# Segment-sum phase: one-hot construction moved from the Vector engine to GpSimd, with tile-relative destinations prepared on the Scalar engine

A Trainium2 kernel in raw Bass, reviewed for correctness before it was run.

## The reference

~~~python
import numpy as np
import jax
import jax.numpy as jnp
def _softmax(x, axis=-1):
    return jax.nn.softmax(x, axis=axis)
def _gelu(x):
    return jax.nn.gelu(x, approximate=True)
def _silu(x):
    return jax.nn.silu(x)
def _sigmoid(x):
    return jax.nn.sigmoid(x)
def _layernorm(x, axis=-1, eps=1e-05):
    m = jnp.mean(x, axis=axis, keepdims=True)
    v = jnp.var(x, axis=axis, keepdims=True)
    return (x - m) / jnp.sqrt(v + eps)
def _scatter_add(tgt, idx, src, axis=0):
    return tgt.at[idx].add(src)
def _segment_sum(src, seg, n):
    return jax.ops.segment_sum(src, seg, n)
kernel_name = 'mk_gps_d1_gnn_r8_869160'
def setup_inputs(seed: int=0):
    np.random.seed(seed)
    _w = jnp.asarray
    def _rec_inputs():
        import jax
        import jax.numpy as jnp
        _gk = jax.random.key(seed)
        x = -8.776e-05 + 1 * jax.random.normal(jax.random.fold_in(_gk, 1), (6250, 256), jnp.float32)
        src = jax.random.randint(jax.random.fold_in(_gk, 2), (100000,), 0, 6250, jnp.int32)
        dst = jnp.minimum((6250 * jax.random.uniform(jax.random.fold_in(_gk, 3), (100000,)) ** 2.0).astype(jnp.int32), 49999)
        _o = jnp.argsort(dst, stable=True)
        src = src[_o]
        dst = dst[_o]
        edge_attr_64 = 0.000279952 + 1.00013 * jax.random.normal(jax.random.fold_in(_gk, 11), (100000, 64), jnp.float32)
        return (x, src, dst, edge_attr_64)
    x, src, dst, edge_attr_64 = _rec_inputs()
    def _L0_gnn_setup():
        import jax, jax.numpy as jnp
        import numpy as np
        N, E = (2500, 40000)
        IN_CH, EDGE_DIM = (256, 64)
        HEADS, OUT_CH = (8, 32)
        HC = HEADS * OUT_CH
        key = jax.random.key(seed)
        ks = jax.random.split(key, 12)
        s_in = 1.0 / np.sqrt(IN_CH)
        s_e = 1.0 / np.sqrt(EDGE_DIM)
        return {'x': jax.random.normal(ks[0], (N, IN_CH), dtype=jnp.float32), 'edge_index': jax.random.randint(ks[1], (2, E), 0, N, dtype=jnp.int64), 'edge_attr': jax.random.normal(ks[2], (E, EDGE_DIM), dtype=jnp.float32), 'Wq': jax.random.uniform(ks[3], (HC, IN_CH), jnp.float32, -s_in, s_in), 'bq': jnp.zeros((HC,), jnp.float32), 'Wk': jax.random.uniform(ks[4], (HC, IN_CH), jnp.float32, -s_in, s_in), 'bk': jnp.zeros((HC,), jnp.float32), 'Wv': jax.random.uniform(ks[5], (HC, IN_CH), jnp.float32, -s_in, s_in), 'bv': jnp.zeros((HC,), jnp.float32), 'We': jax.random.uniform(ks[6], (HC, EDGE_DIM), jnp.float32, -s_e, s_e), 'Wskip': jax.random.uniform(ks[7], (HC, IN_CH), jnp.float32, -s_in, s_in), 'bskip': jnp.zeros((HC,), jnp.float32)}
    _L0_gnn_all = _L0_gnn_setup()
    _L0_gnn_in = {k: v for k, v in _L0_gnn_all.items() if k in ('Wq', 'bq', 'Wk', 'bk', 'Wv', 'bv', 'We', 'Wskip', 'bskip')}
    del _L0_gnn_all
    def _L0_mix_setup():
        import jax, jax.numpy as jnp
        import numpy as np
        D_MODEL = 256
        NHEAD = 8
        D_HEAD = D_MODEL // NHEAD
        DIM_FF = 1024
        B, L = (4, 2048)
        LN_EPS = 1e-05
        def _layernorm(x, g, b):
            mu = jnp.mean(x, axis=-1, keepdims=True)
            var = jnp.mean((x - mu) ** 2, axis=-1, keepdims=True)
            return (x - mu) * jax.lax.rsqrt(var + LN_EPS) * g + b
        def _phi(x):
            return jnp.where(x > 0, x + 1.0, jnp.exp(x))
        key = jax.random.key(seed)
        ks = jax.random.split(key, 16)
        s_in = 1.0 / np.sqrt(D_MODEL)
        s_ff = 1.0 / np.sqrt(DIM_FF)
        inp = {'x': jax.random.normal(ks[0], (B, L, D_MODEL), dtype=jnp.float32), 'Wq': jax.random.normal(ks[1], (D_MODEL, D_MODEL), dtype=jnp.float32) * s_in, 'bq': jnp.zeros((D_MODEL,), jnp.float32), 'Wk': jax.random.normal(ks[2], (D_MODEL, D_MODEL), dtype=jnp.float32) * s_in, 'bk': jnp.zeros((D_MODEL,), jnp.float32), 'Wv': jax.random.normal(ks[3], (D_MODEL, D_MODEL), dtype=jnp.float32) * s_in, 'bv': jnp.zeros((D_MODEL,), jnp.float32), 'Wo': jax.random.normal(ks[4], (D_MODEL, D_MODEL), dtype=jnp.float32) * s_in, 'bo': jnp.zeros((D_MODEL,), jnp.float32), 'W1': jax.random.normal(ks[5], (D_MODEL, DIM_FF), dtype=jnp.float32) * s_in, 'b1': jnp.zeros((DIM_FF,), jnp.float32), 'W2': jax.random.normal(ks[6], (DIM_FF, D_MODEL), dtype=jnp.float32) * s_ff, 'b2': jnp.zeros((D_MODEL,), jnp.float32), 'ln1_g': jnp.ones((D_MODEL,), jnp.float32), 'ln1_b': jnp.zeros((D_MODEL,), jnp.float32), 'ln2_g': jnp.ones((D_MODEL,), jnp.float32), 'ln2_b': jnp.zeros((D_MODEL,), jnp.float32)}
        return inp
    _L0_mix_all = _L0_mix_setup()
    _L0_mix_in = {k: v for k, v in _L0_mix_all.items() if k in ('Wq', 'bq', 'Wk', 'bk', 'Wv', 'bv', 'Wo', 'bo', 'W1', 'b1', 'W2', 'b2', 'ln1_g', 'ln1_b', 'ln2_g', 'ln2_b')}
    del _L0_mix_all
    def _L0_ffn_setup():
        import jax, jax.numpy as jnp
        import numpy as np
        BN_EPS = 0.001
        def _bn(h, g, b, m, v):
            return g * (h - m) * jax.lax.rsqrt(v + BN_EPS) + b
        key = jax.random.key(seed)
        ks = jax.random.split(key, 8)
        B, F, Df = (256, 64, 256)
        E, H, D = (8, 256, 256)
        s1 = 1.0 / np.sqrt(Df)
        s2 = 1.0 / np.sqrt(H)
        return {'x': jax.random.normal(ks[0], (B, F, Df), jnp.float32), 'Wr': jax.random.normal(ks[1], (Df, E), jnp.float32) * s1, 'br': jnp.zeros((E,), jnp.float32), 'W1': jax.random.normal(ks[2], (E, Df, H), jnp.float32) * s1, 'b1': jnp.zeros((E, H), jnp.float32), 'g1': jnp.ones((E, H), jnp.float32), 'be1': jnp.zeros((E, H), jnp.float32), 'm1': jnp.zeros((E, H), jnp.float32), 'v1': jnp.ones((E, H), jnp.float32), 'W2': jax.random.normal(ks[3], (E, H, H), jnp.float32) * s2, 'b2': jnp.zeros((E, H), jnp.float32), 'g2': jnp.ones((E, H), jnp.float32), 'be2': jnp.zeros((E, H), jnp.float32), 'm2': jnp.zeros((E, H), jnp.float32), 'v2': jnp.ones((E, H), jnp.float32), 'Wo': jax.random.normal(ks[4], (E, H, D), jnp.float32) * s2, 'bo': jnp.zeros((E, D), jnp.float32)}
    _L0_ffn_all = _L0_ffn_setup()
    _L0_ffn_in = {k: v for k, v in _L0_ffn_all.items() if k in ('Wr', 'br', 'W1', 'b1', 'g1', 'be1', 'm1', 'v1', 'W2', 'b2', 'g2', 'be2', 'm2', 'v2', 'Wo', 'bo')}
    del _L0_ffn_all
    return {'x': x, 'src': src, 'dst': dst, 'edge_attr_64': edge_attr_64, 'L0_gnn_Wq': _L0_gnn_in['Wq'], 'L0_gnn_bq': _L0_gnn_in['bq'], 'L0_gnn_Wk': _L0_gnn_in['Wk'], 'L0_gnn_bk': _L0_gnn_in['bk'], 'L0_gnn_Wv': _L0_gnn_in['Wv'], 'L0_gnn_bv': _L0_gnn_in['bv'], 'L0_gnn_We': _L0_gnn_in['We'], 'L0_gnn_Wskip': _L0_gnn_in['Wskip'], 'L0_gnn_bskip': _L0_gnn_in['bskip'], 'L0_mix_Wq': _L0_mix_in['Wq'], 'L0_mix_bq': _L0_mix_in['bq'], 'L0_mix_Wk': _L0_mix_in['Wk'], 'L0_mix_bk': _L0_mix_in['bk'], 'L0_mix_Wv': _L0_mix_in['Wv'], 'L0_mix_bv': _L0_mix_in['bv'], 'L0_mix_Wo': _L0_mix_in['Wo'], 'L0_mix_bo': _L0_mix_in['bo'], 'L0_mix_W1': _L0_mix_in['W1'], 'L0_mix_b1': _L0_mix_in['b1'], 'L0_mix_W2': _L0_mix_in['W2'], 'L0_mix_b2': _L0_mix_in['b2'], 'L0_mix_ln1_g': _L0_mix_in['ln1_g'], 'L0_mix_ln1_b': _L0_mix_in['ln1_b'], 'L0_mix_ln2_g': _L0_mix_in['ln2_g'], 'L0_mix_ln2_b': _L0_mix_in['ln2_b'], 'L0_ffn_Wr': _L0_ffn_in['Wr'], 'L0_ffn_br': _L0_ffn_in['br'], 'L0_ffn_W1': _L0_ffn_in['W1'], 'L0_ffn_b1': _L0_ffn_in['b1'], 'L0_ffn_g1': _L0_ffn_in['g1'], 'L0_ffn_be1': _L0_ffn_in['be1'], 'L0_ffn_m1': _L0_ffn_in['m1'], 'L0_ffn_v1': _L0_ffn_in['v1'], 'L0_ffn_W2': _L0_ffn_in['W2'], 'L0_ffn_b2': _L0_ffn_in['b2'], 'L0_ffn_g2': _L0_ffn_in['g2'], 'L0_ffn_be2': _L0_ffn_in['be2'], 'L0_ffn_m2': _L0_ffn_in['m2'], 'L0_ffn_v2': _L0_ffn_in['v2'], 'L0_ffn_Wo': _L0_ffn_in['Wo'], 'L0_ffn_bo': _L0_ffn_in['bo']}
def reference(x, src, dst, edge_attr_64, L0_gnn_Wq, L0_gnn_bq, L0_gnn_Wk, L0_gnn_bk, L0_gnn_Wv, L0_gnn_bv, L0_gnn_We, L0_gnn_Wskip, L0_gnn_bskip, L0_mix_Wq, L0_mix_bq, L0_mix_Wk, L0_mix_bk, L0_mix_Wv, L0_mix_bv, L0_mix_Wo, L0_mix_bo, L0_mix_W1, L0_mix_b1, L0_mix_W2, L0_mix_b2, L0_mix_ln1_g, L0_mix_ln1_b, L0_mix_ln2_g, L0_mix_ln2_b, L0_ffn_Wr, L0_ffn_br, L0_ffn_W1, L0_ffn_b1, L0_ffn_g1, L0_ffn_be1, L0_ffn_m1, L0_ffn_v1, L0_ffn_W2, L0_ffn_b2, L0_ffn_g2, L0_ffn_be2, L0_ffn_m2, L0_ffn_v2, L0_ffn_Wo, L0_ffn_bo):
    import jax
    import jax.numpy as jnp
    def _L0_gnn_ref(x, edge_index, edge_attr, Wq, bq, Wk, bk, Wv, bv, We, Wskip, bskip):
        import jax, jax.numpy as jnp
        import numpy as np
        N, E = (2500, 40000)
        IN_CH, EDGE_DIM = (256, 64)
        HEADS, OUT_CH = (8, 32)
        HC = HEADS * OUT_CH
        n = x.shape[0]
        src, dst = (edge_index[0], edge_index[1])
        q = (x @ Wq.T + bq).reshape(n, HEADS, OUT_CH)
        k = (x @ Wk.T + bk).reshape(n, HEADS, OUT_CH)
        v = (x @ Wv.T + bv).reshape(n, HEADS, OUT_CH)
        e = (edge_attr @ We.T).reshape(-1, HEADS, OUT_CH)
        k_e = k[src] + e
        v_e = v[src] + e
        alpha = jnp.einsum('ehc,ehc->eh', q[dst], k_e) / jnp.sqrt(jnp.float32(OUT_CH))
        m = jax.ops.segment_max(alpha, dst, num_segments=n)
        m = jnp.where(jnp.isfinite(m), m, 0.0)
        p = jnp.exp(alpha - m[dst])
        s = jax.ops.segment_sum(p, dst, num_segments=n)
        w = p / (s[dst] + 1e-16)
        out = jax.ops.segment_sum(v_e * w[:, :, None], dst, num_segments=n)
        out = out.reshape(n, HC) + (x @ Wskip.T + bskip)
        return out
    def _L0_mix_ref(x, Wq, bq, Wk, bk, Wv, bv, Wo, bo, W1, b1, W2, b2, ln1_g, ln1_b, ln2_g, ln2_b):
        import jax, jax.numpy as jnp
        import numpy as np
        D_MODEL = 256
        NHEAD = 8
        D_HEAD = D_MODEL // NHEAD
        DIM_FF = 1024
        B, L = (4, 2048)
        LN_EPS = 1e-05
        def _layernorm(x, g, b):
            mu = jnp.mean(x, axis=-1, keepdims=True)
            var = jnp.mean((x - mu) ** 2, axis=-1, keepdims=True)
            return (x - mu) * jax.lax.rsqrt(var + LN_EPS) * g + b
        def _phi(x):
            return jnp.where(x > 0, x + 1.0, jnp.exp(x))
        Bq, Lq, _ = x.shape
        q = (x @ Wq + bq).reshape(Bq, Lq, NHEAD, D_HEAD)
        k = (x @ Wk + bk).reshape(Bq, Lq, NHEAD, D_HEAD)
        v = (x @ Wv + bv).reshape(Bq, Lq, NHEAD, D_HEAD)
        q_phi = _phi(q)
        k_phi = _phi(k)
        kv = jnp.einsum('blhd,blhe->bhde', k_phi, v)
        k_sum = k_phi.sum(axis=1)
        z = 1.0 / (jnp.einsum('blhd,bhd->blh', q_phi, k_sum) + 1e-06)
        out = jnp.einsum('blhd,bhde,blh->blhe', q_phi, kv, z)
        out = out.reshape(Bq, Lq, D_MODEL) @ Wo + bo
        x = _layernorm(x + out, ln1_g, ln1_b)
        ff = jax.nn.relu(x @ W1 + b1) @ W2 + b2
        x = _layernorm(x + ff, ln2_g, ln2_b)
        return x
    def _L0_ffn_ref(x, Wr, br, W1, b1, g1, be1, m1, v1, W2, b2, g2, be2, m2, v2, Wo, bo):
        import jax, jax.numpy as jnp
        import numpy as np
        BN_EPS = 0.001
        def _bn(h, g, b, m, v):
            return g * (h - m) * jax.lax.rsqrt(v + BN_EPS) + b
        feat = jnp.mean(x, axis=0)
        w = jax.nn.softmax(feat @ Wr + br, axis=-1)
        h = jnp.einsum('bfd,edh->bfeh', x, W1) + b1
        h = jax.nn.relu(_bn(h, g1, be1, m1, v1))
        h = jnp.einsum('bfeh,ehk->bfek', h, W2) + b2
        h = jax.nn.relu(_bn(h, g2, be2, m2, v2))
        y = jnp.einsum('bfeh,ehd->bfed', h, Wo) + bo
        return jnp.einsum('bfed,fe->bfd', y, w)
    edge_index = jnp.stack([src, dst])
    xn = _layernorm(x, axis=-1)
    x = x + _L0_gnn_ref(xn, edge_index, edge_attr_64, L0_gnn_Wq, L0_gnn_bq, L0_gnn_Wk, L0_gnn_bk, L0_gnn_Wv, L0_gnn_bv, L0_gnn_We, L0_gnn_Wskip, L0_gnn_bskip) + _L0_mix_ref(xn[None], L0_mix_Wq, L0_mix_bq, L0_mix_Wk, L0_mix_bk, L0_mix_Wv, L0_mix_bv, L0_mix_Wo, L0_mix_bo, L0_mix_W1, L0_mix_b1, L0_mix_W2, L0_mix_b2, L0_mix_ln1_g, L0_mix_ln1_b, L0_mix_ln2_g, L0_mix_ln2_b)[0]
    x = x + _L0_ffn_ref(_layernorm(x, axis=-1)[None], L0_ffn_Wr, L0_ffn_br, L0_ffn_W1, L0_ffn_b1, L0_ffn_g1, L0_ffn_be1, L0_ffn_m1, L0_ffn_v1, L0_ffn_W2, L0_ffn_b2, L0_ffn_g2, L0_ffn_be2, L0_ffn_m2, L0_ffn_v2, L0_ffn_Wo, L0_ffn_bo)[0]
    return x
_drawn_inputs = setup_inputs
def setup_inputs(seed=0):
    import zlib
    import numpy as np
    out = dict(_drawn_inputs(seed))
    spreads = {'L0_gnn_bq': (0.0, 0.753),
     'L0_gnn_bk': (0.0, 0.8),
     'L0_gnn_bv': (0.0, 0.1),
     'L0_gnn_bskip': (0.0, 0.1),
     'L0_mix_bq': (0.0, 0.8),
     'L0_mix_bk': (0.0, 0.8),
     'L0_mix_bv': (0.0, 0.1),
     'L0_mix_bo': (0.0, 0.1),
     'L0_mix_b1': (0.0, 0.275),
     'L0_mix_b2': (0.0, 0.1),
     'L0_mix_ln1_g': (1.0, 0.2),
     'L0_mix_ln1_b': (0.0, 0.1),
     'L0_mix_ln2_g': (1.0, 0.2),
     'L0_mix_ln2_b': (0.0, 0.1),
     'L0_ffn_br': (0.0, 0.459),
     'L0_ffn_b1': (0.0, 0.636),
     'L0_ffn_g1': (1.0, 0.6),
     'L0_ffn_be1': (0.0, 0.656),
     'L0_ffn_m1': (0.0, 0.638),
     'L0_ffn_v1': (1.0, 0.6),
     'L0_ffn_b2': (0.0, 0.457),
     'L0_ffn_g2': (1.0, 0.587),
     'L0_ffn_be2': (0.0, 0.484),
     'L0_ffn_m2': (0.0, 0.469),
     'L0_ffn_v2': (1.0, 0.6),
     'L0_ffn_bo': (0.0, 0.34)}
    factors = {'L0_mix_Wq': 8.0, 'L0_mix_Wk': 8.0, 'L0_mix_Wv': 8.0}
    for name, (base, spread) in spreads.items():
        noise = np.random.default_rng([zlib.crc32(name.encode()), seed]).standard_normal(out[name].shape)
        drawn = base * np.exp(spread * noise) if base else spread * noise
        out[name] = jnp.asarray(drawn.astype(out[name].dtype))
    for name, factor in factors.items():
        out[name] = (out[name] * factor).astype(out[name].dtype)
    return out
~~~

## The kernel before

This version passed the check below.

Parts that the change does not touch are left out, as marked.

~~~python
from contextlib import ExitStack
import numpy as np
import concourse.bass as bass
from concourse import mybir
F32 = mybir.dt.float32
I32 = mybir.dt.int32
F32R = mybir.dt.float32r
ALU = mybir.AluOpType
ACT = mybir.ActivationFunctionType
AX = mybir.AxisListType.X
N, E_, D, ED = 6250, 100000, 256, 64
H, C = 8, 32
T = 125
NT, ET = N // T, E_ // T
BN = 2 * T
NB = N // BN
FF = 1024
NX = 8
LN_EPS, BN_EPS, Z_EPS, S_EPS = 1e-5, 1e-3, 1e-6, 1e-16
EP, E2 = ET // 2, 2 * T
SB = 18
STEPS = NB * SB
SU = 6
SI = STEPS // SU
assert STEPS >= EP + NT - 1 and SB % SU == 0
RK, R, RA, RP = 6, 6, 3, 6
CH = 16
CE = E_ // CH
CT = ET // CH
RW = H + 2
PV = D + H
LAGQ = 5
LAGP = 2
LAGV = 6
LAG = 2
KV = 128 + H // 2
CUTS = (slice(0, 112), slice(112, T))
WALK = STEPS + LAGQ + SU
BIG = 1.0e30
SCALE = float(C) ** -0.5
R_GNN, R_MKV, R_BO, R_B2, R_G1, R_E1, R_G2, R_E2, R_BR = 0, 1024, 1536, 1792, 2048, 2304, 2560, 2816, 3072
ROWS = 3080
C_BQ, C_B1, C_G1, C_E1, C_FF = 0, 2, 10, 12, 14
COLS = C_FF + 10 * 16
# ... lines 45 to 58 left out
def build(nc, a, out):
    ctx = ExitStack()
    with ctx:
        def sb(name, shape, dt=F32):
            return ctx.enter_context(nc.sbuf_tensor(name, shape, dt))
        def sem(name):
            return ctx.enter_context(nc.semaphore(name))
        def dram(name, shape, dt=F32):
            return nc.dram_tensor(name, shape, dt).ap()
# ... lines 68 to 74 left out
        with early:
            weights = early.enter_context(nc.sbuf_tensor("weights", [128, 12288], F32))
            region_r = early.enter_context(nc.sbuf_tensor("region_r", [128, ET * (RW + 2) + ROWS], F32))
            region_s = early.enter_context(nc.sbuf_tensor("region_s", [128, 11240], F32))
# ... lines 79 to 124 left out
        used = [0]
        def carve(start, *shape, parts=128):
            size = int(np.prod(shape))
            if start is not None:
# ... lines 129 to 141 left out
        xsix = weights[0:T, 12014 + 4 * NT:12014 + 4 * NT + 60].rearrange("p (t k) -> p t k", t=10)
        xn = carve(0, 2, D, parts=T)
        xnt = carve(None, 2, 2, T)
        kv = carve(None, 2, 2 * D, parts=T)
        xnb = carve(None, 2, D, parts=T)
        skp = carve(None, 2, D, parts=T)
        kt = carve(None, 2, D, parts=T)
        krelu = carve(None, 2, D, parts=T)
        kexp = carve(None, 2, D, parts=T)
        kphi = carve(None, 2, D, parts=T)
        vone = carve(None, 2, 2, 129, parts=T)
        zero = carve(None, 129)
        assert used[0] <= 8200
        mxt = carve(0, 2, 2, BN)
        mres = carve(None, 2, D, parts=T)
        mq, mqe, mqp = (carve(None, 2, BN) for _ in range(3))
        mat = carve(None, 2, BN)
        mx1 = carve(None, 2, D, parts=T)
        mx1t = carve(None, 2, BN)
        mh = carve(None, 8, BN)
        my = carve(None, 2, 2, D, parts=T)
        mout = rows[:, R_MKV:R_BO].rearrange("p (t d) -> p t d", t=2)
        mx2 = carve(None, 2, D, parts=T)
        rec_tail = rec[:, :, :].rearrange("p e m -> p (e m)")[:, ET * H:ET * RW]
        mxn = rec_tail[:, 0:4 * D].rearrange("p (u t d) -> p u t d", u=2, t=2)
        matn = rec_tail[:, 4 * D:6 * D].rearrange("p (t d) -> p t d", t=2)
        mden = rec_tail[:, 6 * D:6 * D + 4 * H].rearrange("p (o t h) -> p o t h", o=2, t=2)
        assert used[0] <= 8200
        wf, wl = region_s[0:SI, 8200:8200 + EP], region_s[0:SI, 8600:8600 + EP]
        wz, wi = region_s[0:SI, 9000:9000 + EP].bitcast(I32), region_s[0:SI, 9400:9400 + EP].bitcast(I32)
        walk_k = sb("walk_k", [SI, 2 * SU], I32)
        dstb = carve(8200, RA, E2, parts=T).bitcast(I32)
        jb_all = carve(None, STEPS, parts=T)
        jneg = carve(None, STEPS, parts=T)
        walk = carve(None, 3, WALK, parts=1).bitcast(I32)
        q_all = x_all
        tail = weights[:, 8192:12288]
        kg_a = tail[0:T, 0:3 * 4 * D].rearrange("p (r w d) -> p r w d", r=3, w=2)
        kg_b = rows[:, 0:4 * D].rearrange("p (w d) -> p w d", w=2)
        kg = [kg_a[:, r] for r in range(3)] + [kg_b] + [kv_more[:, r] for r in range(2)]
        att_b = weights[0:ED, 0:RP * E2].rearrange("p (r t) -> p r t", r=RP)
        hott = tail[0:T, 3072:3072 + RA * E2].rearrange("p (r n) -> p r n", r=RA)
        scores = rec[:, :, :].rearrange("p e m -> p (e m)")[:, 0:ET * H]
        sc_a = region_x[:, 0:CE]
        sc_m = region_x[:, CE:2 * CE + 1]
        sc_f = region_s[:, 0:CE]
        CUT = 3072
        sc_d = [weights[:, 0:CUT].bitcast(I32), weights[:, 8192:8192 + CE - CUT + 1].bitcast(I32)]
        acc = region_x[0:T, :].rearrange("p (t f) -> p t f", t=NT)
        vg = carve(0, R, 2, D, parts=T)
        pv = carve(None, R, 2, D + H + 1, parts=T)
        hot = carve(None, RA, 2, T, parts=T)
        assert used[0] <= 8200
        fres = carve(12 * 2 * BN, 2, 2, D, parts=T)
        fgn = fxn = carve(None, 2, D, parts=T)
        fx2 = carve(None, 2, 2, D, parts=T)
        fxh, fxl = (parts_x[:, i] for i in range(2))
        fh = carve(None, 2, 2, BN)
        fh1h, fh1l, fh2h, fh2l = (parts_h[:, i] for i in range(4))
        fw = carve(None, 2, 2, NX, parts=T)
        fwt = carve(None, 2, BN, parts=NX)
        fyb = carve(None, 2, 2, D, parts=T)
        psum = ctx.enter_context(nc.psum_tensor("psum", [128, 8, 512], F32))
        c_a, c_b, c_ff, c_walk = sem("const_a"), sem("const_b"), sem("const_ff"), sem("const_walk")
        dve_o, act_o, pool_o = sem("dve_order"), sem("act_order"), sem("pool_order")
        bn_ready = sem("bn_ready")
        x_in = [sem(f"x_in{i}") for i in range(5)]
        a_stored = [sem(f"a_stored{u}") for u in range(2)]
        xn_ready, xn_turned, xnt_ready, xnb_ready = sem("xn_ready"), sem("xn_turned"), sem("xnt_ready"), sem("xnb_ready")
        sq_done, kv_done, mkv_done, sq_read, gnn_out = sem("sq_done"), sem("kv_done"), sem("mkv_done"), sem("sq_read"), sem("gnn_out")
        kt_ready, kexp_ready, kphi_ready, state_done = sem("kt_ready"), sem("kexp_ready"), sem("kphi_ready"), sem("state_done")
        wa_up, wa_low, xnt_low = sem("wa_up"), sem("wa_low"), sem("xnt_low")
        zero_ready, state_ready, skip_row_ready = sem("zero_ready"), sem("state_ready"), sem("skip_row_ready")
        m_in = [sem(f"m_in{u}") for u in range(2)]
        m_xn_in = [sem(f"m_xn_in{u}") for u in range(2)]
        m_q, m_exp, m_phi = sem("m_q"), sem("m_exp"), sem("m_phi")
        m_nd, m_an, m_att, m_at, m_o, m_x1 = sem("m_nd"), sem("m_an"), sem("m_att"), sem("m_at"), sem("m_o"), sem("m_x1")
        m_t, m_tc, m_h, m_hr, m_y, m_outr = sem("m_t"), sem("m_tc"), sem("m_h"), sem("m_hr"), sem("m_y"), sem("m_outr")
        m_stored, m_y_read, m_res_in = sem("m_stored"), sem("m_y_read"), sem("m_res_in")
        gather_go = sem("gather_go")
        gathered = [sem(f"gathered{r}") for r in range(RK)]
        att_in = [sem(f"att_in{r}") for r in range(RP)]
        dstb_in = [sem(f"dstb_in{r}") for r in range(RA)]
        jneg_ready = sem("jneg_ready")
        e_done, idx_ready, kv_added, hott_ready, q_done, mult_done, red_done, score_done = (
# ... lines 227 to 236 left out
        ve_stored = [sem(f"ve_stored{r}") for r in range(RK)]
        meta_ready = sem("meta_ready")
        v_in = [sem(f"v_in{r}") for r in range(R)]
        hot_ready, pv_ready, sum_done, acc_done = sem("hot_ready"), sem("pv_ready"), sem("sum_done"), sem("acc_done")
        f_in = [sem(f"f_in{u}") for u in range(2)]
        f_xn, f_t, f_tc, f_lg, f_sm, f_ex, f_w = sem("f_xn"), sem("f_t"), sem("f_tc"), sem("f_lg"), sem("f_sm"), sem("f_ex"), sem("f_w")
# ... lines 243 to 247 left out
        CONST_A, CONST_B = 16 * 6, 16 * 8
        block = ctx.enter_context(nc.Block())
        def node_rows(t_expr, k=1):
            return bass.ds(t_expr * T, k * T)
        def tile_pair(ref, place):
            return ref[:, bass.ds(place, 2, CH), :]
        def before(b, e, d):
# ... lines 255 to 257 left out
        def store_mix(eng, b):
            eng.wait_ge(m_outr, b + 1)
            eng.dma_start(res_d[bass.ds(b * BN, BN), :].rearrange("(t p) d -> p t d", p=T), mout[:, :, :]).then_inc(m_stored, 16)
        def twice(eng, n, body, order=()):
            body(0, 0)
# ... lines 263 to 275 left out
        def _(sp):
# ... lines 277 to 294 left out
            with nc.allow_non_contiguous_dma(reason="one row to every partition"):
                sp.dma_start(jb_all, jb_d.rearrange("i s -> (i s)").partition_broadcast(T)).then_inc(walk_in, 16)
            def store_rows(tab, t, rows_of, u):
                for cut in CUTS:
                    sp.dma_start(tab[bass.ds(t * T + cut.start, cut.stop - cut.start), :], rows_of[cut]).then_inc(a_stored[u], 16)
            def store_a(t, u):
                sp.wait_ge(xnt_ready, t + 1)
# ... lines 302 to 313 left out
            sp.dma_start(we[:, :], a["w_e"]).then_inc(c_b, 16)
            sp.dma_start(iota[:, :], a["iota"]).then_inc(c_b, 16)
            sp.dma_start(wr[:, :, :], a["w_r"].rearrange("(c p) n -> p c n", p=128)).then_inc(c_b, 16)
            sp.dma_start(bo_e[:, :], a["bo_e"]).then_inc(c_b, 16)
# ... lines 318 to 320 left out
            def load_mix(b, u):
                wait(sp, m_x1, b - 1)
                sp.dma_start(mxt[:, u], xnt_d[:, :, bass.ds(b * BN, BN)].rearrange("c p n -> p c n")).then_inc(m_in[u], 16)
            def load_xn(b, u):
                wait(sp, m_x1, b - 1)
                sp.dma_start(mxn[:, u], xn_d[bass.ds(b * BN, BN), :].rearrange("(t p) d -> p t d", p=T)).then_inc(m_xn_in[u], 16)
            def load_skip(b):
                wait(sp, m_outr, b)
                sp.dma_start(mres[:, :, :], skip_d[bass.ds(b * BN, BN), :].rearrange("(t p) d -> p t d", p=T)).then_inc(m_res_in, 16)
            dst_all = a["dst"]
            sp.wait_ge(walk_in, 64)
            regs = [sp.alloc_register(f"sp_pair{s}") for s in range(SU)]
            def load_dst(k, ra, reg):
                i = sp.snap(reg, min_val=0, max_val=EP - 1)
                wait(sp, hott_ready, k - RA + 1)
                sp.dma_start(dstb[:, ra, :], dst_all[bass.ds(i * E2, E2)].partition_broadcast(T)).then_inc(dstb_in[ra], 16)
            def store_ve(k, s):
                sp.wait_ge(kv_added, k + 1)
# ... lines 339 to 342 left out
            def b_body(b, u):
                for s in range(SB):
# ... lines 345 to 350 left out
                    wait(sp, e_done, k - RP + 1)
                    sp.dma_start(att_b[:, s % RP, :], a["attr_t"][:, bass.ds(i * E2, E2)]).then_inc(att_in[s % RP], 16)
                    load_dst(k, ra, regs[s % SU])
                    if s == 1 and not (isinstance(b, int) and b < 2):
# ... lines 355 to 368 left out
            with nc.allow_non_contiguous_dma(reason="replicates dst over the heads"):
                for c in range(CH):
                    for piece, cut in zip(sc_d, (slice(0, CUT), slice(CUT - 1, CE))):
                        sp.dma_start(piece[c * H:(c + 1) * H, :],
                                     dst_flat[c:c + 1, cut].broadcast_to((H, cut.stop - cut.start))).then_inc(dst_in, 16)
                store_mix(sp, NB - 2)
                load_skip(NB - 1)
# ... lines 376 to 389 left out
            sp.wait_ge(exped, 1)
            def d_body(it):
                for s in range(SU):
                    k = it * SU + s
                    wait(sp, pv_ready, k - R + 1)
                    for cut in CUTS:
                        sp.dma_start(vg[cut, s], ve_d[bass.ds(k, 1), cut].rearrange("o p w d -> p (o w) d")).then_inc(v_in[s], 16)
            d_body(0)
            with sp.Fori(1, SI) as it:
                d_body(it)
            sp.wait_ge(acc_done, STEPS)
            def load_res(b, u):
                if not (isinstance(b, int) and b < 2):
                    sp.wait_ge(f_xn, b - 1)
                sp.dma_start(fres[:, u], res_d[bass.ds(b * BN, BN), :].rearrange("(t p) d -> p t d", p=T)).then_inc(f_in[u], 16)
            def store_out(b, u):
                sp.wait_ge(f_outr, b + 1)
                sp.dma_start(out[bass.ds(b * BN, BN), :].rearrange("(t p) d -> p t d", p=T), fyb[:, u]).then_inc(f_stored[u], 16)
            load_res(0, 0)
            load_res(1, 1)
# ... lines 410 to 413 left out
            e_body(1, 1)
            with sp.Fori(1, (NB - 2) // 2) as it:
                e_body(it * 2, 0)
                e_body(it * 2 + 1, 1)
# ... lines 418 to 421 left out
            sp.wait_ge(f_stored[1], 16 * (NB // 2))
        @block.gpsimd
        def _(pool):
            pool.dma_start(wz[:, :], a["dst_last"].broadcast_to((SI, EP))).then_inc(last_in, 16)
            nc.gpsimd.iota(wi[:, :], [[T, EP]], base=0, channel_multiplier=0).then_inc(walk_steps, 1)
            nc.gpsimd.iota(walk_k[:, 0:SU], [[T, SU]], base=0, channel_multiplier=T * SU).then_inc(walk_steps, 1)
            nc.gpsimd.iota(walk_k[:, SU:2 * SU], [[1, SU]], base=0, channel_multiplier=SU).then_inc(walk_steps, 1)
            nc.gpsimd.iota(node_i[:, :], [[0, 1]], base=0, channel_multiplier=1).then_inc(walk_steps, 1)
            pool.dma_start(src_t[:, :], a["src_t"]).then_inc(c_walk, 16)
            pool.dma_start(dst_t[:, :], a["dst_t"]).then_inc(c_walk, 16)
            pool.wait_ge(skip_row_ready, 1)
            def a_body(t, u):
                pool.wait_ge(xn_ready, t + 1)
                if not (isinstance(t, int) and t < 2):
                    pool.wait_ge(a_stored[u], (t - u) * 56)
                nc.gpsimd.tensor_tensor(xnb[:, u, :], xn[:, u, :], rows[:, R_BO:R_BO + D], ALU.add)
                x_t = x_all[:, bass.ds(t, 1), :].rearrange("p o d -> p (o d)")
                nc.gpsimd.tensor_tensor(x_t, x_t, skip_row, ALU.add).then_inc(xnb_ready, 1)
            twice(pool, NT, a_body)
            for u in range(2):
                pool.wait_ge(a_stored[u], 16 * 7 * (NT // 2))
            def b_body(b):
                for s in range(SB):
                    k, r = b * SB + s, s % RK
                    pool.wait_ge(idx_ready, k + 1)
                    wait(pool, ve_stored[r], (b * (SB // RK) + s // RK) * 32)
                    pool.sem_inc(gather_go, 1)
                    for w in range(2):
                        nc.gpsimd.indirect_dma_start(
                            kg[r][:, w, :], None, kv_tab, bass.IndirectOffsetOnAxis(idx[:, r, w:w + 1], 0)
                        ).then_inc(gathered[r], 16)
            b_body(0)
            with pool.Fori(1, NB) as b:
                b_body(b)
            pool.wait_ge(back, CT)
            nc.gpsimd.memset(acc[:, NT // 2:NT, :], 0.0).then_inc(acc_zero, 1)
        @block.tensor
        def _(pe):
            mm, tr = nc.tensor.matmul, nc.tensor.transpose
            pe.wait_ge(c_a, CONST_A)
            pe.wait_ge(zero_ready, 1)
            for c in range(2):
                mm(psum[:, 6 + c, 0:129], zero[:, 0:128], zero[:, :], start=True, stop=False)
            def mm3(to, lhs, rhs, start, stop):
                mm(to, lhs[0], rhs[0], start=start, stop=False)
                mm(to, lhs[0], rhs[1], start=False, stop=False)
                return mm(to, lhs[1], rhs[0], start=False, stop=stop)
            def turn(t, u):
                pe.wait_ge(xn_ready, t + 1)
                wait(pe, xnt_ready, t - 1)
                for c in range(2):
                    last = tr(psum[:, u, c * T:(c + 1) * T], xn[:, u, c * 128:(c + 1) * 128], ident[0:T, 0:T])
                last.then_inc(xn_turned, 1)
            def state(t, u):
                pe.wait_ge(kphi_ready, t + 1)
                for c in range(2):
                    last = mm(psum[:, 6 + c, 0:129], kphi[:, u, c * 128:(c + 1) * 128], vone[:, u, c, :],
                              start=False, stop=False)
                last.then_inc(state_done, 1)
            def a_body(t, u, first=False, last_tile=False):
                pe.wait_ge(xnt_low, t + 1)
                for half, (read, done) in enumerate(((sq_read, sq_done), (gnn_out, kv_done))):
                    wait(pe, read, t)
                    if first:
                        pe.wait_ge(wa_low, half + 1)
                    for c in range(2):
                        last = mm3(psum[0:T, 2 + half, :], [x[:, u, c, :] for x in (xnt_h, xnt_l)],
# ... lines 489 to 503 left out
            a_body(1, 1)
            with pe.Fori(1, NT // 2 - 1) as it:
                a_body(it * 2, 0)
                a_body(it * 2 + 1, 1)
# ... lines 508 to 627 left out
            def sums(k, s):
                pe.wait_ge(hot_ready, k + 1)
                pe.wait_ge(pv_ready, k + 1)
                bank = psum[0:T, 4 + s % 2, 0:PV]
                wait(pe, acc_done, k - 1)
                for w in range(2):
                    last = mm(bank, hot[:, s % RA, w, :], pv[:, s, w, 0:PV], start=(w == 0), stop=(w == 1))
                last.then_inc(sum_done, 1)
            def d_body(it):
                for s in range(SU):
                    sums(it * SU + s, s)
# ... lines 639 to 729 left out
        def _(act):
            copy, fn = nc.scalar.copy, nc.scalar.activation
            order = Order(act, act_o)
            def a_body(t, u):
# ... lines 734 to 737 left out
                copy(xnt[:, u].rearrange("p c n -> p (c n)"), psum[:, u, 0:2 * T])
                copy(xnt_h[:, u].rearrange("p c n -> p (c n)"), psum[:, u, 0:2 * T]).then_inc(xnt_ready, 1)
                if not (isinstance(t, int) and t == 0):
                    phi_k(t - 1, 1 - u)
            def phi_k(t, u):
                act.wait_ge(kt_ready, t + 1)
                wait(act, kphi_ready, t - 1)
                fn(krelu[:, u, :], kt[:, u, :], ACT.Relu)
                fn(kexp[:, u, :], kt[:, u, :], ACT.Exp).then_inc(kexp_ready, 1)
            act.wait_ge(c_a, CONST_A)
            for half in range(2):
                cut = slice(half * 512, (half + 1) * 512)
                copy(wcat_p[0][:, :, cut], wcat[:, :, cut]).then_inc(wa_up, 1)
            copy(wmkv_p[0], wmkv).then_inc(wa_up, 1)
            twice(act, NT, a_body)
            phi_k(NT - 1, 1)
# ... lines 754 to 760 left out
            def start_edges(k, s, reg):
                i = act.snap(reg, min_val=0, max_val=EP - 1)
                wait(act, red_done, k - RK + 1)
                copy(idx[:, s % RK, :], src_t[:, bass.ds(i * 2, 2)]).then_inc(idx_ready, 1)
            def one_hot(k, s, turn_of):
                act.wait_ge(dstb_in[s % RA], turn_of * 16)
                wait(act, q_done, k - RA + 1)
                order(fn(hott[:, s % RA, :], dstb[:, s % RA, :], ACT.Abs, bias=jneg[:, bass.ds(k, 1)]))
                fn(hott[:, s % RA, :], hott[:, s % RA, :], ACT.Relu, bias=1.0, scale=-1.0).then_inc(hott_ready, 1)
            def mix(b, g):
                if g == "phi":
                    act.wait_ge(m_q, b + 1)
                    for c in range(2):
                        fn(mq[:, c, :], psum[:, 7, c * BN:(c + 1) * BN], ACT.Relu, bias=cols[:, C_BQ + c:C_BQ + c + 1])
                        last = fn(mqe[:, c, :], psum[:, 7, c * BN:(c + 1) * BN], ACT.Exp, bias=cols[:, C_BQ + c:C_BQ + c + 1])
                    last.then_inc(m_exp, 1)
                elif g == "turn":
                    act.wait_ge(m_att, b + 1)
                    copy(mat[:, :, :].rearrange("p c n -> p (c n)"), psum[:, 4, 0:2 * BN]).then_inc(m_at, 1)
                elif g == "turn1":
                    act.wait_ge(m_t, b + 1)
                    for c in range(2):
                        last = fn(mx1t[:, c, :], psum[:, 4, c * BN:(c + 1) * BN], ACT.Identity,
                                  scale=cols[:, C_G1 + c:C_G1 + c + 1], bias=cols[:, C_E1 + c:C_E1 + c + 1])
                    last.then_inc(m_tc, 1)
                else:
                    pair = g
                    act.wait_ge(m_h, b * 4 + pair + 1)
                    for o in range(2):
                        n = 2 * pair + o
                        last = fn(mh[:, n, :], psum[:, 5 + pair % 2, o * BN:(o + 1) * BN], ACT.Relu,
                                  bias=cols[:, C_B1 + n:C_B1 + n + 1])
                    last.then_inc(m_hr, 1)
            mix_at, late_at = {0: "phi", 8: "turn"}, {0: "turn1", 4: 0, 6: 1, 8: 2, 10: 3}
            def b_body(b, u):
                for s in range(SB):
                    k = b * SB + s
                    if s % SU == 0:
                        act.load(regs, walk[0:1, 0, bass.ds(k, SU)])
                    start_edges(k, s, regs[s % SU])
                    one_hot(k, s, b * (SB // RA) + s // RA + 1)
                    if s in mix_at:
                        mix(b, mix_at[s])
                    if s in late_at and not (isinstance(b, int) and b == 0):
                        mix(b - 1, late_at[s])
                    if s == 14 and not (isinstance(b, int) and b < 2):
                        store_mix(act, b - 2)
            twice(act, NB, b_body, (order,))
            for g in late_at.values():
                mix(NB - 1, g)
            order.reset()
            act.wait_ge(score_done, STEPS)
            for bt in range(CT):
                act.wait_ge(turned, bt + 1)
                copy(sc_a[:, bt * T:(bt + 1) * T], psum[:, bt % 4, 0:T]).then_inc(turned_out, 1)
            act.wait_ge(shifted, 1)
            fn(sc_a, sc_a, ACT.Exp, scale=SCALE).then_inc(exped, 1)
            sview = rec[:, :, :].rearrange("p (b c) m -> p b c m", c=CH)
            for bt in range(CT):
                act.wait_ge(back, bt + 1)
                copy(sview[:, bt, :, 0:H], psum[0:T, bt % 4, 0:128].rearrange("p (c h) -> p c h", c=CH)).then_inc(back_out, 1)
            act.wait_ge(back_out, CT)
            act.wait_ge(rec_ready, 1)
            def d_body(it):
                act.load(regs, walk[0:1, 2, bass.ds(it * SU + LAGP, SU)])
                for s in range(SU):
                    k = it * SU + s
                    place = act.snap(regs[s], min_val=0, max_val=ET - CH - 1)
                    wait(act, sum_done, k - R + 1)
                    copy(pv[:, s, :, D:D + H + 1], tile_pair(rec, place)[:, :, 0:H + 1]).then_inc(meta_ready, 1)
            d_body(0)
            with act.Fori(1, SI) as it:
                d_body(it)
            act.wait_ge(acc_done, STEPS)
            def turned_x(b, u):
                act.wait_ge(f_t, b + 1)
                if not (isinstance(b, int) and b < 2):
                    act.wait_ge(f_lg, b)
                    act.wait_ge(f_h1, (b - 1) * NX)
                copy(fxh[:, u].rearrange("p c n -> p (c n)"), psum[:, 6, 0:2 * BN]).then_inc(f_xh, 1)
            def upper_weights(e):
                for i in range(3):
                    copy(wxh[i][:, e].rearrange("p c n -> p (c n)"), wx[i][:, e].rearrange("p c n -> p (c n)")).then_inc(f_wh, 1)
            def relu(done, used, low, ready, bk, to, layer, b, e):
                n = b * NX + e
                act.wait_ge(done, n + 1)
                wait(act, low, n)
                for o in range(2):
                    col = e * 2 + o
                    last = fn(fh[:, layer, o, :], psum[:, bk + e % 2, o * BN:(o + 1) * BN], ACT.Relu,
                              bias=bns[:, layer, 1, col:col + 1], scale=bns[:, layer, 0, col:col + 1])
                order(last)
                wait(act, used, n - 1)
                copy(to[:, e % 2].rearrange("p c n -> p (c n)"), fh[:, layer].rearrange("p c n -> p (c n)")).then_inc(ready, 1)
            def e_body(b, u, last_block=False):
                for e in range(NX):
                    if isinstance(b, int) and b == 0 and e < NX - 2:
                        upper_weights(e + 2)
                    relu(f_h1, f_h2, f_r1, f_r1h, 0, fh1h, 0, b, e)
                    if e == 0:
                        act.wait_ge(f_sm, b + 1)
                        fn(fsm[:, u, 0:16], fsm[:, u, 0:16], ACT.Exp).then_inc(f_ex, 1)
                    if before(b, e, 1):
                        relu(f_h2, f_y, f_r2, f_r2h, 2, fh2h, 1, *before(b, e, 1))
                    if e == 1:
                        act.wait_ge(f_wt, b + 1)
                        copy(fwt[:, u, :], psum[0:NX, 7, 256:256 + BN]).then_inc(f_wtc, 1)
                    if e == 6 and not last_block:
                        turned_x(b + 1, 1 - u)
            act.wait_ge(c_ff, 48)
            copy(wr_h[:, :, :], wr[:, :, :]).then_inc(f_wh, 1)
            upper_weights(0)
            upper_weights(1)
# ... lines 874 to 877 left out
            order.reset()
            with act.Fori(1, NB // 2) as it:
                e_body(it * 2, 0)
                e_body(it * 2 + 1, 1)
# ... lines 882 to 885 left out
        def _(dve):
            tt, ts, stt = nc.vector.tensor_tensor, nc.vector.tensor_scalar, nc.vector.scalar_tensor_tensor
            order = Order(dve, dve_o)
            def signal(ins, sem, value):
# ... lines 890 to 954 left out
            def phi_k(t, u):
                dve.wait_ge(kexp_ready, t + 1)
                wait(dve, state_done, t - 1)
                stt(kphi[:, u, :], kexp[:, u, :], 1.0, krelu[:, u, :], ALU.min, ALU.add).then_inc(kphi_ready, 1)
            def tables(t, u, last_tile):
                dve.wait_ge(sq_done, t + 1)
# ... lines 961 to 1019 left out
            dve.wait_ge(walk_in, 64)
            ts(jneg, jb_all, -1.0, node[:, 0:1], ALU.mult, ALU.subtract).then_inc(jneg_ready, 1)
            order(nc.vector.memset(scores, 0.0))
            order.reset()
# ... lines 1024 to 1047 left out
            def mix(b, u, g):
                if g == "phi":
                    dve.wait_ge(m_exp, b + 1)
                    stt(mqp, mqe, 1.0, mq, ALU.min, ALU.add).then_inc(m_phi, 1)
                elif g == "attend":
                    dve.wait_ge(m_nd, b + 1)
# ... lines 1054 to 1122 left out
            for layer in range(2):
# ... lines 1124 to 1129 left out
                order(tt(bias, bias, scale, ALU.mult))
                tt(bias, bias, be_, ALU.add).then_inc(bn_ready, 1)
            order.reset()
            dve.wait_ge(dst_in, 16 * 2 * CH)
# ... lines 1134 to 1137 left out
            for piece, at in zip(sc_d, (1, CUT)):
                n = piece.shape[1] - 1
                last = tt(sc_m[:, at:at + n], piece[:, 1:n + 1], piece[:, 0:n], ALU.is_equal)
            last.then_inc(mask_ready, 1)
            dve.wait_ge(mask_ready, 1)
# ... lines 1143 to 1148 left out
            dve.wait_ge(turned, CT)
            by_place = rec[:, :, :].rearrange("p (b c) m -> p c b m", c=CH)
            nc.vector.tensor_copy(by_place[:, :, :, H], dst_t[:, :].rearrange("p (c b) -> p c b", c=CH)).then_inc(rec_ready, 1)
            dve.wait_ge(m_stored, 16 * NB)
# ... lines 1153 to 1159 left out
            nc.vector.memset(fence[:, 4, 0:1], 0.0)
            tt(fence[:, 4, 1:CH], fence[:, 2, 1:CH], fence[:, 3, 0:CH - 1], ALU.is_equal)
            order(tt(fence[:, 5, :], fence[:, 2, :], fence[:, 3, :], ALU.is_equal))
            order(ts(fence[:, 4:6, :], fence[:, 4:6, :], BIG, -BIG, ALU.mult, ALU.add))
            nc.vector.memset(fence[:, 8:10, :], -BIG)
            order(tt(fence[:, 6, :], fence[:, 4, :], fence[:, 5, :], ALU.add))
            order(scan(fence[:, 7, :], fence[:, 6, :], fence[:, 0, :], -BIG, ALU.add, ALU.max))
            order(tt(fence[:, 8, 1:CH], fence[:, 7, 0:CH - 1], fence[:, 4, 1:CH], ALU.add))
            order(nc.vector.memset(fence[:, 6, CH - 1:CH], -BIG))
            order(tt(fence[:, 6, 0:CH - 1], fence[:, 4, 1:CH], fence[:, 5, 0:CH - 1], ALU.add))
            order(scan(fence[:, 7, ::-1], fence[:, 6, ::-1], fence[:, 1, ::-1], -BIG, ALU.add, ALU.max))
            tt(fence[:, 9, 0:CH - 1], fence[:, 7, 1:CH], fence[:, 4, 1:CH], ALU.add).then_inc(carry_ready, 1)
            dve.wait_ge(fence_in, 32)
            order(scan(sc_f, m_fwd, sc_a, ends[:, 4:5], ALU.add, ALU.max))
            order(scan(sc_f[:, ::-1], m_bwd, sc_f[:, ::-1], ends[:, 5:6], ALU.add, ALU.max))
            tt(sc_a, sc_a, sc_f, ALU.subtract).then_inc(shifted, 1)
            dve.wait_ge(back, CT)
            order(nc.vector.memset(acc[:, 0:NT // 2, :], 0.0))
            order.reset()
            dve.wait_ge(acc_zero, 1)
            def add(k, s, reg):
                j = dve.snap(reg, min_val=0, max_val=NT - 1)
                dve.wait_ge(sum_done, k + 1)
                wait(dve, acc_done, k)
                to = acc[:, bass.ds(j, 1), :].rearrange("p o f -> p (o f)")
                tt(to, to, psum[0:T, 4 + s % 2, 0:PV], ALU.add).then_inc(acc_done, 1)
            def d_body(it):
                dve.load(regs, walk[0:1, 1, bass.ds(it * SU + LAGQ - LAG, SU)])
                for s in range(SU):
                    k = it * SU + s
                    dve.wait_ge(meta_ready, k + 1)
                    wait(dve, sum_done, k - RA + 1)
                    stt(hot[:, s % RA], iota[:, :].unsqueeze(1).broadcast_to((T, 2, T)), jb_all[:, bass.ds(k, 1)],
                        pv[:, s, :, D + H:D + H + 1].broadcast_to((T, 2, T)), ALU.add, ALU.is_equal).then_inc(hot_ready, 1)
                    dve.wait_ge(v_in[s], it * 32 + 32)
                    tt(pv[:, s, :, 0:D].rearrange("p w (h c) -> p w h c", h=H), vg[:, s].rearrange("p w (h c) -> p w h c", h=H),
                       pv[:, s, :, D:PV].unsqueeze(3).broadcast_to((T, 2, H, C)), ALU.mult).then_inc(pv_ready, 1)
                    if s >= LAG or not (isinstance(it, int) and it == 0):
                        add(k - LAG, s, regs[s])
            d_body(0)
            with dve.Fori(1, SI) as it:
                d_body(it)
            dve.load(regs, walk[0:1, 1, STEPS + LAGQ - LAG:STEPS + LAGQ - LAG + SU])
            for s in range(LAG):
                add(STEPS - LAG + s, s, regs[s])
            dve.wait_ge(acc_done, STEPS)
            def residual(b, u):
                dve.wait_ge(f_in[u], (b // 2 + 1) * 16 if isinstance(b, int) else (b - u) * 8 + 16)
                wait(dve, f_t, b)
                both = acc[:, bass.ds(b * 2, 2), :]
                rs = fsm[:, u, 16:32].rearrange("p (t h) -> p t h", t=2)
                order(ts(rs, both[:, :, D:PV], S_EPS, None, ALU.add))
                order(nc.vector.reciprocal(rs, rs))
                for t in range(2):
                    one = acc[:, bass.ds(b * 2 + t, 1), :].rearrange("p o f -> p (o f)")
                    i = tt(fgn[:, t, :].rearrange("p (h c) -> p h c", h=H), one[:, 0:D].rearrange("p (h c) -> p h c", h=H),
                           rs[:, t, :].unsqueeze(2).broadcast_to((T, H, C)), ALU.mult)
                order(i)
                order(tt(fx2[:, u], fgn, fres[:, u], ALU.add))
                norm_stats(fx2[:, u])
            def residual_norm(b, u):
                norm_apply(fx2[:, u], fxn).then_inc(f_xn, 1)
            def lower_x(b, u):
                dve.wait_ge(f_xh, b + 1)
# ... lines 1224 to 1238 left out
            def router(b, u):
                dve.wait_ge(f_lg, b + 1)
                lg = logits[u]
                order(tt(lg, psum[0:T, 7, 0:16].rearrange("p (t e) -> p t e", t=2),
                         rows[:, R_BR:R_BR + NX].unsqueeze(1).broadcast_to((T, 2, NX)), ALU.add))
                order(nc.vector.tensor_reduce(mx, lg, AX, ALU.max))
                tt(lg, lg, mx.broadcast_to((T, 2, NX)), ALU.subtract).then_inc(f_sm, 1)
            def gates(b, u):
                dve.wait_ge(f_ex, b + 1)
# ... lines 1248 to 1314 left out
_OUT = (N, D)
def kernel(**inputs):
# ... lines 1317 to 1356 left out
    aps = {n: nc.dram_tensor("in_" + n, v.shape, _mybir.dt.from_np(v.dtype), kind="ExternalInput").ap()
           for n, v in arrays.items()}
    out = nc.dram_tensor("out_0", _OUT, F32, kind="ExternalOutput").ap()
# ... lines 1360 to 1363 left out
~~~

## The change

In the phase that sums weighted edge values per destination node, the Vector engine built the one-hot matrix, scaled the values and added each partial sum into `acc`. The change takes the one-hot off that engine. The Scalar engine combines each edge's destination with the step's tile base into a small `place_in` buffer, and GpSimd, idle in this phase, compares `iota` with it to fill `hot`. The destination column leaves `pv`, and the Vector engine's wait loosens from the depth of `hot` (3) to that of `pv` (6).

~~~diff
--- before.py
+++ after.py
@@ -188,10 +188,11 @@
         CUT = 3072
         sc_d = [weights[:, 0:CUT].bitcast(I32), weights[:, 8192:8192 + CE - CUT + 1].bitcast(I32)]
         acc = region_x[0:T, :].rearrange("p (t f) -> p t f", t=NT)
         vg = carve(0, R, 2, D, parts=T)
-        pv = carve(None, R, 2, D + H + 1, parts=T)
+        pv = carve(None, R, 2, D + H, parts=T)
         hot = carve(None, RA, 2, T, parts=T)
+        place_in = carve(None, R, 2, parts=T)
         assert used[0] <= 8200
         fres = carve(12 * 2 * BN, 2, 2, D, parts=T)
         fgn = fxn = carve(None, 2, D, parts=T)
         fx2 = carve(None, 2, 2, D, parts=T)
@@ -454,8 +455,19 @@
             with pool.Fori(1, NB) as b:
                 b_body(b)
             pool.wait_ge(back, CT)
             nc.gpsimd.memset(acc[:, NT // 2:NT, :], 0.0).then_inc(acc_zero, 1)
+            def d_body(it):
+                for s in range(SU):
+                    k = it * SU + s
+                    pool.wait_ge(meta_ready, k + 1)
+                    wait(pool, sum_done, k - RA + 1)
+                    for w in range(2):
+                        last = nc.gpsimd.tensor_scalar(hot[:, s % RA, w, :], iota[:, :], place_in[:, s, w:w + 1], None, ALU.is_equal)
+                    last.then_inc(hot_ready, 1)
+            d_body(0)
+            with pool.Fori(1, SI) as it:
+                d_body(it)
         @block.tensor
         def _(pe):
             mm, tr = nc.tensor.matmul, nc.tensor.transpose
             pe.wait_ge(c_a, CONST_A)
@@ -826,9 +838,10 @@
                 for s in range(SU):
                     k = it * SU + s
                     place = act.snap(regs[s], min_val=0, max_val=ET - CH - 1)
                     wait(act, sum_done, k - R + 1)
-                    copy(pv[:, s, :, D:D + H + 1], tile_pair(rec, place)[:, :, 0:H + 1]).then_inc(meta_ready, 1)
+                    copy(pv[:, s, :, D:D + H], tile_pair(rec, place)[:, :, 0:H])
+                    fn(place_in[:, s, :], tile_pair(rec, place)[:, :, H], ACT.Identity, bias=jb_all[:, bass.ds(k, 1)]).then_inc(meta_ready, 1)
             d_body(0)
             with act.Fori(1, SI) as it:
                 d_body(it)
             act.wait_ge(acc_done, STEPS)
@@ -1187,11 +1200,9 @@
                 dve.load(regs, walk[0:1, 1, bass.ds(it * SU + LAGQ - LAG, SU)])
                 for s in range(SU):
                     k = it * SU + s
                     dve.wait_ge(meta_ready, k + 1)
-                    wait(dve, sum_done, k - RA + 1)
-                    stt(hot[:, s % RA], iota[:, :].unsqueeze(1).broadcast_to((T, 2, T)), jb_all[:, bass.ds(k, 1)],
-                        pv[:, s, :, D + H:D + H + 1].broadcast_to((T, 2, T)), ALU.add, ALU.is_equal).then_inc(hot_ready, 1)
+                    wait(dve, sum_done, k - R + 1)
                     dve.wait_ge(v_in[s], it * 32 + 32)
                     tt(pv[:, s, :, 0:D].rearrange("p w (h c) -> p w h c", h=H), vg[:, s].rearrange("p w (h c) -> p w h c", h=H),
                        pv[:, s, :, D:PV].unsqueeze(3).broadcast_to((T, 2, H, C)), ALU.mult).then_inc(pv_ready, 1)
                     if s >= LAG or not (isinstance(it, int) and it == 0):
~~~

## The check

The check is the build for the chip, then a run in the instruction-level simulator with its race detector on. The run must end, and the outputs must be finite and agree with the reference within bounds. The ways it can end:

A. it passes
B. a data race: two accesses to the same memory (SBUF, PSUM or DRAM) that nothing orders, a PSUM bank conflict among them
C. a semaphore race: a wait that different increments can meet, or an increment or clear that is not ordered with a wait and can change what the wait sees
D. deadlock or hang: instructions wait on each other for ever, whether the build finds the cycle, the simulator stops, or the run times out
E. NaN or inf turns up in an output or on the way
F. wrong values: finite, but they differ from the reference by more than the check allows
G. a read of memory that was never written or still holds another tile's data, or an access out of bounds
H. the build refuses the kernel: no space, an operand or instruction that the hardware rules do not allow, or a check of the builder such as low-precision accumulation
I. the chip stops the program with an error

## The review, before the run

**Index arithmetic.** The removed instruction computed `(iota + jb_all[k]) is_equal dst`, with `ALU.add, ALU.is_equal` and the destination from `pv[:, s, :, D + H]`. A match therefore means `iota == dst - jb`.

The new code writes `place_in` with `fn(place_in[:, s, :], ..., ACT.Identity, bias=jb_all[:, bass.ds(k, 1)])`. An activation computes `func(scale * in + bias)`, and no scale is given, so `place_in = dst + jb`. GpSimd then tests `iota == dst + jb`. For fixed data the two tests agree only where `jb` is 0.

Nothing in the diff negates `jb_all`, `iota` or `dst_t`. The sign of `jb_all` can also be read from `ts(jneg, jb_all, -1.0, node[:, 0:1], ALU.mult, ALU.subtract)`. That gives `-jb - node`, which `one_hot` adds to `dstb` before Abs, so `jb` is the positive base of the tile.

With numbers: in tile 1 `jb` = 125. An edge with `dst` = 130 should match column 5, but `place_in` is 255 and `iota` stops at 124. Every step with `jb` of 125 or more gives an all-zero `hot`. Only tile 0 of the 50 node tiles still gets its sums.

The results stay finite. PSUM receives zeros through `start=(w == 0)`, `acc` stays 0, the reciprocal of `0 + S_EPS` is about 1e16, and 0 times that is 0. The attention term vanishes for about 6125 nodes. Its size is a few tenths per element, and the final norm and FFN carry the error on. That is far more than rounding.

**Space.** `vg` 3072 + `pv` 3168 + `hot` 750 + `place_in` 12 = 7002, below 8200. This is the same total as before.

**Overlap with earlier tenants.** `hot` now starts at 6240 and shares ten columns with `sc_f` (0 to 6250). The last read of `sc_f` increments `shifted`. ACT waits on it before `exped`, and Pool waits `back`, which comes after. `mh` and `my` were finished with before `rec_ready` and `shifted`. Safe.

**Overlap with later tenants.** `fres` covers `hot` and `place_in`, and `fh` covers `jb_all`. Both are written after `acc_done` reaches STEPS, which follows every read through `hot_ready`, `sum_done` and the adds. Safe.

**`place_in` slots.** There are six, indexed by `s`. ACT waits `sum_done` >= k-5, so sums(k-6) is done, and that sum needed the Pool read of the same slot. Safe.

**`hot` slots.** There are three. Pool waits `sum_done` >= k-2, so sums(k-3) has read the slot. Safe.

**`pv` slots.** The Vector engine waits `sum_done` >= k-5 before overwriting. The unsignalled ACT copy precedes the `fn` that increments `meta_ready` on the same in-order engine, as in `phi_k`. Safe.

**Counts.** `meta_ready` and `hot_ready` rise once per step: 6 + 74*6 = 450 = STEPS. `hot_ready` still has one producer, now Pool.

**Deadlock.** sums(k) needs hot(k), pv(k) and `acc_done` >= k-1. hot(k) needs `sum_done` >= k-2, and add(k-2) needs `sum_done` >= k-1. All point backwards, so there is no cycle.

**Visibility.** Pool reads `iota` only after `meta_ready`, and ACT reads `jb_all` after `rec_ready`. Both follow the Scalar engine's earlier waits on the loads.

**Operands.** `iota` is [T, T], each scalar is a [T, 1] fp32 pointer, and the bias is [T, 1]. GpSimd touches only SBUF, as the Trainium skill's "GPSIMD Engine Reference" requires. `is_equal` with a pointer scalar on GpSimd is the only new operand form, with a small risk of refusal. All values are integers below 2^24, so equality is exact.

**Least trust:** the `ACT.Identity` line with `bias=jb_all`, where the base moved across the equality without changing sign.

Chances: A 2%, B 2%, C 0.5%, D 1%, E 0.5%, F 90%, G 0.5%, H 3%, I 0.5%.

Forecast: F.

## The result

The version gave wrong values.

~~~text
output 0 (6250, 256): relative error 1.634e-01 (under 2e-2 is asked for); farthest at (4369, 120): 1.935219645500183 for -1.0198612213134766
~~~

## Why

**The fault.** The tile base changed sides of the equality without changing sign.

Before the change, one instruction on the Vector engine did the test: `stt(hot[:, s % RA], iota..., jb_all[:, bass.ds(k, 1)], pv[:, s, :, D + H:D + H + 1]..., ALU.add, ALU.is_equal)`. It compares `iota + jb` with the destination, so column n of `hot` is 1 where n = dst - jb.

The new code splits that between two engines. The Scalar engine runs `fn(place_in[:, s, :], tile_pair(rec, place)[:, :, H], ACT.Identity, bias=jb_all[:, bass.ds(k, 1)])`. The Trainium skill's page "ScalarE: Activation LUTs" gives the result as the function of scale times input plus bias. No scale is passed here, so `place_in` = dst + jb. GpSimd then tests `iota` against `place_in` with `ALU.is_equal`, so column n is 1 where n = dst + jb.

**The arithmetic.** The printed code fixes the sign of `jb_all`. `jneg` is made as -jb - node, and `one_hot` adds it to `dstb` before `ACT.Abs`, so a match there needs dst = jb + node. The base is therefore 125 times the tile number.

Destinations are not negative, so from tile 1 on dst + jb is at least 125. With T = 125, `iota` goes no higher than 124. No column matches, and `hot` is all zeros for every step whose base is not 0. Steps with base 0 build the same one-hot as before.

**From there to the message.**
- The matmul in `sums` multiplies by zeros and puts zeros in its bank.
- `add` then leaves `acc` at 0 for tiles 1 to 49.
- In `residual`, the reciprocal of 0 + `S_EPS` is about 1e16, and 0 times that is 0, so everything stays finite.
- The attention sum of those nodes is missing from `fx2`. The norm and the FFN carry the loss to the output.

The reported place fits. Row 4369 lies in tile 34 (rows 4250 to 4374, base 4250), where `place_in` is at least 4250.

**Smallest repair (not run).** Pass `scale=-1.0` to the `ACT.Identity` call, so that `place_in` = jb - dst. On GpSimd, replace `place_in[:, s, w:w + 1], None, ALU.is_equal` by `place_in[:, s, w:w + 1], 0.0, ALU.add, ALU.is_equal`. The test becomes iota + jb - dst == 0, which is the old condition. All values are small integers, exact in fp32. This would cure the cause and not merely quiet the check. Negating only the input is not enough without the matching change on GpSimd. Negating only the bias would give `place_in` = dst - jb and need no change on GpSimd, but it needs a table of -jb, and `jneg` is not one, since it holds -jb - node.

**Lines that have nothing to do with it.** The narrower `pv`, the carving of `place_in`, the move of the one-hot to GpSimd, and the Vector engine's wait going from `RA` to `R` do not alter the condition.

**Not settled.** The message gives one overall error and one position. It does not show that tile 0 is right or that every other tile is wrong; that comes from the arithmetic. It does not label which of the two printed values is the kernel's. No run with the sign corrected is shown, so a second, smaller error in the change is not excluded by a run.

## On a chip

A chip would give the same wrong sums: the fault is in the arithmetic, and the Trainium skill's page "ScalarE: Activation LUTs" describes the activation's scale and bias exactly as used above. No race or other timing is involved, and nothing in the code shown would raise an error, so the loss would be silent. No run on a chip is shown.

## The review in hindsight

The review was right in both letter and cause. The deciding step was to write the old and the new condition as equations in `iota`: "A match therefore means `iota == dst - jb`" against "GpSimd then tests `iota == dst + jb`".

The two conditions differ wherever `jb` is not 0, whatever its sign. The review also read the sign from the `jneg` line, which shows how the test fails, and it worked one edge through with numbers (`jb` = 125, `dst` = 130, `place_in` = 255).

One statement lacks support: "Its size is a few tenths per element" is an estimate with no line behind it. The forecast did not need it, since losing the whole attention term for 49 of 50 tiles was enough. The risk it left open that the build might refuse `is_equal` with a pointer scalar on GpSimd did not come about, since the run reached the comparison of outputs.

## What to carry to other kernels

When a fused compare such as (a + b) == c is split over two instructions or engines, solve both versions for the same variable and compare the signs of every term. Find the sign of a stored table from another of its uses. Then try one value in the first tile and one in a later tile, because a base of 0 in the first tile hides the error. In this kernel a one-hot that matches nothing gives finite zeros, because `S_EPS` keeps the division finite, and it was the comparison with the reference that reported the loss.
